# A change to a kernel

A Trainium2 kernel in raw Bass. Each change is traced through the code before it is run; then its result is given, and at the end why.

## The inputs

From the reference program:

~~~python
kernel_name = 'mk_xattn_ffn_d1_seqx_r8_4f8848'
~~~

The reference program's inputs, by name, type and shape:

~~~text
x: float32 [4, 256, 256]
ctx_1024: float32 [4, 256, 128]
L0_xattn_in_proj_w: float32 [256, 128]
L0_xattn_conv_w: float32 [256, 4]
L0_xattn_conv_b: float32 [256]
L0_xattn_x_proj_w: float32 [40, 256]
L0_xattn_dt_proj_w: float32 [256, 8]
L0_xattn_dt_proj_b: float32 [256]
L0_xattn_A_log: float32 [256, 16]
L0_xattn_D: float32 [256]
L0_ffn_sw1: float32 [2, 256, 176]
L0_ffn_sb1: float32 [2, 176]
L0_ffn_sw2: float32 [2, 176, 256]
L0_ffn_sb2: float32 [2, 256]
L0_ffn_rw1: float32 [32, 256, 176]
L0_ffn_rb1: float32 [32, 176]
L0_ffn_rw2: float32 [32, 176, 256]
L0_ffn_rb2: float32 [32, 256]
L0_ffn_router_w: float32 [256, 32]
L0_ffn_router_b: float32 [32]
~~~

## The kernel

This version passes the check below. Parts that the changes do not touch are left out, as marked.

~~~python
from contextlib import ExitStack
import concourse.bass as bass
from concourse import mybir
F32 = mybir.dt.float32
F32R = mybir.dt.float32r
BF16 = mybir.dt.bfloat16
ALU = mybir.AluOpType
ACT = mybir.ActivationFunctionType
AX = mybir.AxisListType
P = 128
B, L, DX = 4, 256, 256
DC_IN = 128
KD = DX // P
NS, DR, KC = 16, 8, 4
NR, NSH, HID, TOPK = 32, 2, 176, 6
NT_S = -(-NSH * HID // P)
NT_R = NR * HID // P
NT = NT_S + NT_R
PAIRS = [[0, 1], [2]] + [[t, t + 1] for t in range(NT_S, NT, 2)]
NP = len(PAIRS)
NPR = NT_R // 2
NC = NS // 2
GROW = 16
GEXP = P // GROW
NG = NR // GEXP
NPART = HID // GROW
NBC = 2 * NS
NXA = NBC + DR
EPS = 1e-5
LOWEST = -3.0e38
HUGE = 3.0e38
WCH = 4
NW = -(-NT // WCH)
WRING = 4
BRING = 4
PAR = {}
# ... lines 37 to 41 left out
NPAR = _at
NPAR_EARLY = PAR["cb"][1]
ZB = 4
SKEW = 3
RING = 6
B2_AT = 4
SINGLE0 = NP - NPR
BURING = 4
UNITS = [(("bu", _c, _k), max(2 * _c + _k - 1, 0)) for _c in range(NC) for _k in range(KD)]
for _c in range(NC):
    for _k in range(KD):
        _u = 2 * _c + _k
        UNITS += [(("decay", _c, _k), max(_u - 1, 0)), (("scan", _c, _k), _u),
                  (("prod", _c, _k), _u), (("fold", _c, _k), _u)]
ZGATE = [("stats", 2), ("rs1", 3), ("nb1", 4), ("zz", 5), ("ez1", 6), ("ez2", 7), ("ez3", 8), ("zmul", 10)]
BACK = [("yfold", 16), ("x1", 17), ("x1s", 18), ("mean", 19), ("centre", 19), ("sq", 19), ("sqs", 19), ("var", 20), ("r2", 20), ("norm", 20), ("logits", 21),
        ("xh", 21), ("xl", 21), ("top", 21), ("ex", 22), ("gates", 22), ("turn", 23)]
THIS = UNITS + ZGATE + BACK
NEXT = [("xin", 14), ("cv0", 15), (("taps", 1, KC), 16), ("econv", 17), ("uclip", 17), ("usig", 18), ("u", 19), ("xall", 20),
        ("dtl", 21), ("dt", 21), ("sp", 22), ("over", 22), ("delta", 23)]
BEHIND = ("var", "logits", "xall", "dt", "turn")
HEAD = [(("warm", None, 11), 0), ("xin", 0), (("warm", None, 16), 0), ("cv0", 0), (("taps", 1, KC), 0), (("warm", "conv_done", 6), 0), ("econv", 0), ("uclip", 0),
        (("warm", "uclip_done", 8), 0), ("usig", 0), ("w1h", 0), ("w1l", 0), (("warm", "usig_done", 4), 0), ("u", 0), ("stats", 0), ("xall", 0),
        ("dtl", 0), ("w1h", 0), ("w1l", 0), ("dt", 0), ("sp", 0), ("over", 0), ("rs1", 0), ("w1h", 0), ("delta", 0), ("nb1", 0)]
HEAD += [(("bu", 0, _k), 0) for _k in range(KD)]
for _c in range(NC):
    HEAD += [(("decay", _c, _k), 0) for _k in range(KD)]
    HEAD += [(("bu", _c + 1, _k), 0) for _k in range(KD)] if _c + 1 < NC else []
    HEAD += [("w1l", 0)] if _c in (1, 3, 5, 6, 7) else []
    HEAD += [(n, 0) for n in ((), (), ("zz",), ("ez1",), ("ez2",), ("ez3",), ("zmul",), ())[_c]]
    HEAD += [("w1h", 0)] if _c in (1, 2, 4, 5) else []
    HEAD += [("xin", 1), ("cv0", 1)] if _c == NC - 1 else []
    for _k in range(KD):
        HEAD += [(("scan", _c, _k), 0), (("prod", _c, _k), 0)]
    HEAD += [(("sum", _c - 1), 0)] if _c else []
HEAD += [("w1h", 0), ("w1l", 0), (("warm", None, 12), 0), (("sum", NC - 1), 0), ("w1h", 0), ("w1l", 0), ("w1h", 0), ("w1l", 0),
         (("taps", 1, 2), 1), (("warm", None, 22), 0), ("w1h", 0), ("x1", 0), ("mean", 0), (("warm", None, 13), 0), (("taps", 2, 3), 1),
         ("centre", 0), ("sq", 0), ("w1l", 0), (("taps", 3, KC), 1), ("var", 0), ("econv", 1), ("uclip", 1), ("r2", 0),
         (("warm", None, 31), 0), ("norm", 0), ("usig", 1), ("xh", 0), ("logits", 0), ("w1h", 0), ("w1l", 0), ("u", 1), ("xl", 0),
         ("top", 0), ("ex", 0), ("xall", 1), ("gates", 0), ("dtl", 1)]
OPEN = [[("dt", 1), ("sp", 1), ("over", 1), ("delta", 1)],
        [("spread", 0), ("turn", 0)],
        [("acc_free", 0)] +
        [(n, 1) for n in (("bu", 0, 0), ("decay", 0, 0), ("bu", 0, 1), ("decay", 0, 1), ("bu", 1, 0), ("scan", 0, 0), ("prod", 0, 0),
                          ("decay", 1, 0), ("bu", 1, 1), ("scan", 0, 1), ("prod", 0, 1), ("decay", 1, 1), ("scan", 1, 0),
                          ("prod", 1, 0), ("fold", 1, 0), "stats")]]
SPLIT = []
BIG = 2.0 ** 63
def xattn_ffn_kernel(nc: bass.Bass, xT_d, xr_d, ctx_d, par_d, small_d, w1_d, w2_d, bc_d, gates_d, out_d):
    ctx = ExitStack()
    with ctx:
        def sb(name, shape, dt=F32):
            return ctx.enter_context(nc.sbuf_tensor(name, shape, dt))
        def ps(name, shape, dt=F32):
            return ctx.enter_context(nc.psum_tensor(name, shape, dt))
        def sem(name):
            return ctx.enter_context(nc.semaphore(name))
# ... lines 99 to 102 left out
        w1h = sb("w1h", [P, NT, KD * P], F32R)
        w1l = sb("w1l", [P, NT, KD * P], F32R)
        w2 = sb("w2", [P, RING, 2, DX])
        with nc.sbuf_tensor("bt", [P, BRING, 2, L], F32) as bt, nc.sbuf_tensor("ct", [P, BRING, 2, L], F32) as ct:
# ... lines 107 to 111 left out
        def pv(name):
            return par[:, PAR[name][0]:PAR[name][1]]
        win, cb, dtb, dd, rb, b1, ident = (pv(n) for n in ("win", "cb", "dtb", "dd", "rb", "b1", "ident"))
# ... lines 115 to 126 left out
        rs1 = sb("rs1", [P, KD])
        nb1 = sb("nb1", [P, KD])
        cv = sb("cv", [P, KD, L])
        e1 = sb("e1", [P, KD, L])
        u = sb("u", [P, KD, L])
        xd = sb("xd", [NXA, L])
        delta = sb("delta", [P, KD, L])
        du = sb("du", [P, KD, L])
# ... lines 135 to 139 left out
        dtl = xd[NBC:NXA, :]
        sp, ez = e1, cv
        y = pr[:, :, 0:L]
        xs, sq = ya[:, :, L:2 * L], y
        wide = ya[:, :, 0:L]
        x1s, sqs = ya[:, 0, 0:L], ya[:, 1, 0:L]
        r2, n1, n2 = pr[:, 0, L:2 * L], pr[:, 1, L:2 * L], pr[:, 0, 0:L]
        xh = sb("xh", [P, 2, KD, L], F32R)
        xl = sb("xl", [P, 2, KD, L], F32R)
# ... lines 149 to 164 left out
        acc = ps("acc", [P, KD, L])
        dA = [ps(f"dA{k}", [P, 2, L]) for k in range(KD)]
        xdt, xc = dA
# ... lines 168 to 171 left out
        ld_w1 = [sem(f"ld_w1_{i}") for i in range(WRING)]
        ld_b = [sem(f"ld_b_{i}") for i in range(BRING)]
        ld_c = [sem(f"ld_c_{i}") for i in range(BRING)]
        ld_w2 = [sem(f"ld_w2_{i}") for i in range(RING)]
        ld_g = [sem(f"ld_g_{i}") for i in range(2)]
        w1h_done, w1l_done = sem("w1h_done"), sem("w1l_done")
        dve_front_step, dve_z_step, dve_back_step, dve_router_step = (sem(n) for n in ("dve_front_step", "dve_z_step",
                                                                                        "dve_back_step",
                                                                                        "dve_router_step"))
        act_front_step, act_z_step = sem("act_front_step"), sem("act_z_step")
        aexp_done, aneg_done, const_done = sem("aexp_done"), sem("aneg_done"), sem("const_done")
        names = ["xin_done", "conv_done", "econv_done", "u_done", "xall_done", "dtl_done", "bc_spilled", "dt_done", "abs_done", "wide_done", "half_done", "half_added", "spread_done",
                 "v_done", "sp_done", "delta_done", "zz_done", "ez_done", "zmul_done", "bu_done", "da_ready",
                 "scan_done", "prod_done", "y_folded", "x1_done", "x1_halved", "sq_halved", "xs_done", "mean_done", "sq_done", "xc_done", "var_done", "r2_done",
                 "xh_done", "xl_done", "logits_done", "nm_done", "ex_done", "g34_done", "turned", "gates_done",
                 "z_ready", "relu_done", "hg_done", "ot_done", "stored", "spilled", "lnvar_done", "aggr_done", "rs1_done", "nb1_done",
                 "cv0_done", "y_added", "uclip_done", "usig_done", "hh_done", "hl_done", "w2h_done", "w2l_done",
                 "l2_done", "ones_done"]
        S = {n: sem(n) for n in names}
        block = ctx.enter_context(nc.Block())
        def wait_w2(eng, b, p):
            eng.wait_ge(ld_w2[p % RING], b * (16 * NP // RING) + 16 * (p // RING + 1))
        def wait_bc(eng, ld, b, c):
            eng.wait_ge(ld[c % BRING], b * (16 * NC // BRING) + 16 * (c // BRING + 1))
        def flat(t):
            return t[:, :, :].rearrange("p a b -> p (a b)")
        class Steps:
            def __init__(self, eng, s, per):
                self.eng, self.s, self.n, self.per, self.base = eng, s, per, per, 0
            def start(self, b):
                assert self.n == self.per, self.n
                self.n, self.base = 0, b * self.per
            def did(self, ins):
                ins.then_inc(self.s, 1)
                self.n += 1
            def wait(self):
                self.eng.wait_ge(self.s, self.base + self.n)
            def then(self, ins):
                self.did(ins)
                self.wait()
        def run(eng, pair, step):
            def beside(b, p, this=True, later=True):
                return ([(n, b + 1) for n, at in THIS if this and at == p] +
                        [(n, b + 2) for n, at in NEXT if later and at == p])
# ... lines 216 to 230 left out
        def before(b, p, d):
            return (b, p - d) if p >= d else (b - 1, p - d + NP)
        def exists(b, p, d):
            return not (type(b) is int and b == 0 and p < d)
        def split(b, p):
            return p in SPLIT or (type(b) is int and b == B - 1)
        def nth_split(b, p):
            return b * len(SPLIT) + sum(split(b, q) for q in range(p + 1))
        def final_batch(b):
            return type(b) is int and b == B - 1
        def total(b, k):
            return dA[0][:, 0, :] if k and final_batch(b) else acc[:, k, :]
        def first(b):
            return type(b) is int and b == 0
        def xin(b):
            return z[ZB - 1] if type(b) is int and b == 1 else misc
        def newton(b):
            return (z[1][:, 0, :], z[2][:, 0, :]) if first(b) else (n1, n2)
        def products(b, c):
            return (pr, ya)[c % 2] if first(b) else (pr if c else ya)
        @block.sync
        def _(eng):
            eng.dma_start(par[:, 0:NPAR_EARLY], par_d[:, 0:NPAR_EARLY]).then_inc(ld_early, 16)
            eng.dma_start(ctxT[:, 0], ctx_d[:, 0]).then_inc(ld_early, 16)
            eng.dma_start(xr[:, 0], xr_d[:, 0]).then_inc(ld_xr, 16)
            eng.dma_start(par[:, NPAR_EARLY:], par_d[:, NPAR_EARLY:]).then_inc(ld_par, 16)
# ... lines 257 to 259 left out
            def load_w1(i):
                a, e = i * WCH, min(NT, (i + 1) * WCH)
                if i >= WRING:
                    eng.wait_ge(w1l_done, i - WRING + 1)
                eng.dma_start(stage[:, i % WRING, 0:(e - a) * KD * P].rearrange("p (t m) -> p t m", m=KD * P),
                              w1_d[:, a:e, :]).then_inc(ld_w1[i % WRING], 16)
            def spill_bc(b):
                eng.wait_ge(S["dtl_done"], b + 1)
                eng.dma_start(bc_d[b % 2], xd[0:NBC, :]).then_inc(S["bc_spilled"], 16)
            def load_bc(b, c):
                if b * NC + c >= BRING:
                    eng.wait_ge(S["prod_done"], (b * NC + c - BRING + 1) * KD)
                else:
                    eng.wait_ge(S["bc_spilled"], 16)
                if c == 0:
                    eng.wait_ge(S["bc_spilled"], 16 * b + 16)
                for row, dst, ld in ((2 * c, bt, ld_b), (NS + 2 * c, ct, ld_c)):
                    eng.dma_start(dst[:, c % BRING], bc_d[b % 2, row:row + 2, :].rearrange(
                        "(o n) l -> o n l", o=1).broadcast_to([P, 2, L])).then_inc(ld[c % BRING], 16)
            def load_w2(p):
                t, n = PAIRS[p][0], len(PAIRS[p])
                eng.dma_start(w2[:, p % RING, 0:n, :], w2_d[:, t:t + n, :]).then_inc(ld_w2[p % RING], 16)
            def load_xr(b):
                eng.dma_start(xr[:, b % 2], xr_d[:, b]).then_inc(ld_xr, 16)
            def store(b):
                eng.wait_ge(S["ot_done"], b + 2)
                eng.dma_start(out_d[:, :, b, :], x1[:, b % 2]).then_inc(S["stored"], 16)
            def next_w2(b, p):
                eng.wait_ge(S["l2_done"], b * NP + p + 1)
                load_w2((p + RING) % NP)
            def load_gates(b, half):
                for g in (2 * half, 2 * half + 1):
                    eng.dma_start(gt[:, g, :], gates_d[b % 2, g * GEXP:(g + 1) * GEXP, :].rearrange(
                        "(e o) l -> e o l", o=1).broadcast_to([GEXP, GROW, L])).then_inc(ld_g[half], 16)
            for i in range(3):
                load_w1(i)
            eng.dma_start(ctxT[:, 1], ctx_d[:, 1]).then_inc(ld_ctx, 16)
            spill_bc(0)
            load_bc(0, 0)
            load_bc(0, 1)
            load_w1(3)
            load_bc(0, 2)
            load_bc(0, 3)
            load_w1(4)
            load_w1(5)
            load_bc(0, 4)
            load_bc(0, 5)
            load_w1(6)
            load_bc(0, 6)
            load_w1(7)
            load_bc(0, 7)
            for p in range(RING):
                load_w2(p)
# ... lines 313 to 318 left out
            for b in range(B):
# ... lines 320 to 327 left out
                for p in range(NP):
# ... lines 329 to 346 left out
                    if p == 6 and b == 0:
                        eng.wait_ge(S["xin_done"], 2)
                        for f in range(2, B):
                            eng.dma_start(ctxT[:, f % 2], ctx_d[:, f]).then_inc(ld_ctx, 16)
# ... lines 351 to 353 left out
                    elif b:
                        next_w2(b - 1, p - SKEW + NP)
            eng.wait_ge(S["half_added"], 1)
            eng.dma_start(out_d[:, 0, B - 1, :], x1[:, (B - 1) % 2, 0, :]).then_inc(S["stored"], 16)
            eng.wait_ge(S["ot_done"], B + 1)
# ... lines 359 to 361 left out
        def _(pe):
            def sum_states(c):
                for k in range(KD):
                    for j in range(2):
                        if j == 0:
                            pe.wait_ge(S["prod_done"], c * KD + k + 1)
                        mm = pe.matmul(acc[:, k, :], ident, (pr, ya)[c % 2][:, k, j * L:(j + 1) * L],
                                       start=c + k + j == 0, stop=c == NC - 1 and j == 1, skip_group_check=True)
                mm.then_inc(S["y_added"], 1)
            def step(name, b):
                if name[0] == "sum":
# ... lines 373 to 379 left out
                elif name == "xin":
# ... lines 381 to 387 left out
                    for k in range(KD):
                        mm = pe.matmul(xin(b)[:, k, :], win[:, k * P:(k + 1) * P], ctxT[:, b % 2, :], start=True, stop=True)
                    mm.then_inc(S["xin_done"], 1)
                elif name == "xall":
                    if first(b):
                        pe.wait_ge(ld_par, 32)
                    else:
                        pe.wait_ge(S["prod_done"], b * NC * KD)
                    pe.wait_ge(S["u_done"], b + 1)
                    for k in range(KD):
                        mm = pe.matmul(xdt[0:NXA, 0, :], xall[:, k, :], u[:, k, :], start=k == 0, stop=k == KD - 1)
                    mm.then_inc(S["xall_done"], 1)
                elif name == "dt":
                    pe.wait_ge(S["dtl_done"], b + 1)
                    for k in range(KD):
                        mm = pe.matmul(xdt[:, k, :], dtw[:, k * P:(k + 1) * P], dtl, start=True, stop=True)
                    mm.then_inc(S["dt_done"], 1)
                elif name == "mean":
                    if first(b):
                        pe.wait_ge(const_done, 3)
                    if first(b):
                        pe.wait_ge(S["x1_done"], 1)
                        for k in range(KD):
                            mm = pe.matmul(misc[:, 0, :], meanw[:], x1[:, 0, k, :], start=k == 0, stop=k == KD - 1)
                    else:
                        pe.wait_ge(S["x1_halved"], b)
                        mm = pe.matmul(misc[:, 0, :], meanw[:], x1s, start=True, stop=True)
                    mm.then_inc(S["mean_done"], 1)
                elif name == "var":
                    if first(b):
                        pe.wait_ge(S["sq_done"], 1)
                        for k in range(KD):
                            mm = pe.matmul(misc[:, 0, :], meanw[:], sq[:, k, :], start=k == 0, stop=k == KD - 1)
                    else:
                        pe.wait_ge(S["sq_halved"], b)
                        mm = pe.matmul(misc[:, 0, :], meanw[:], sqs, start=True, stop=True)
                    mm.then_inc(S["var_done"], 1)
                elif name == "spread":
                    pe.wait_ge(S["wide_done"], 1)
                    for g in range(2):
                        for t in range(2):
                            mm = pe.matmul(acc[:, g, t * P:(t + 1) * P], wide[:, t, g * P:(g + 1) * P], ident,
                                           start=True, stop=True)
                    mm.then_inc(S["spread_done"], 1)
                elif name == "acc_free":
                    pe.wait_ge(ld_g[0], 32)
                elif name == "turn":
                    pe.wait_ge(S["g34_done"], b + 1)
                    for t in range(2):
                        mm = pe.matmul(misc[0:NR + NSH, 1, t * P:(t + 1) * P], g34[:, t, :], ident, start=True, stop=True)
                    mm.then_inc(S["turned"], 1)
                elif name == "logits":
                    pe.wait_ge(S["xs_done"], b + 1)
                    for t in range(2):
                        for k in range(KD):
                            mm = pe.matmul(misc[:, t, 0:NR], xs[:, k, t * P:(t + 1) * P], rw[:, k, :],
                                           start=k == 0, stop=k == KD - 1)
                    mm.then_inc(S["logits_done"], 1)
            def second_layer(b, p):
                if split(b, p):
# ... lines 448 to 457 left out
                for i, k in order:
# ... lines 459 to 465 left out
                        for n, (weights, h) in enumerate(parts):
# ... lines 467 to 469 left out
                            if last and final_batch(b) and k == 0:
                                mm.then_inc(S["half_done"], 1)
                mm.then_inc(S["l2_done"], 1)
                if p == B2_AT:
                    for k in range(KD):
                        pe.matmul(total(b, k), b2x[:, k * P:(k + 1) * P], gT[:], start=False, stop=False,
                                  skip_group_check=True)
            def pair(b, p, beside):
# ... lines 478 to 481 left out
                for i, t in enumerate(PAIRS[p]):
                    if t % WCH == 0:
                        pe.wait_ge(w1l_done, t // WCH + 1)
                    for k in range(KD):
# ... lines 486 to 489 left out
                        mm = pe.matmul(z[p % ZB][:, i, :], w1h[:, t, one], xh_, start=False, stop=k == KD - 1)
                mm.then_inc(S["z_ready"], 1)
                for name, at in beside:
                    if name not in BEHIND:
# ... lines 494 to 503 left out
        def _(act):
# ... lines 505 to 507 left out
            def split_w1(n):
                for i in todo[:n]:
                    a, e = i * WCH, min(NT, (i + 1) * WCH)
                    act.wait_ge(ld_w1[i % WRING], 16 * (i // WRING + 1))
                    act.activation(w1h[:, a:e, :].rearrange("p t m -> p (t m)"), stage[:, i % WRING, 0:(e - a) * KD * P],
                                   ACT.Copy).then_inc(w1h_done, 1)
                del todo[:n]
            def step(name, b):
                if name == "cv0":
                    fr.start(b)
                    if first(b):
                        act.wait_ge(ld_early, 32)
                    else:
                        act.wait_ge(S["zmul_done" if type(b) is int and b == 1 else "ez_done"], b)
                    act.wait_ge(S["xin_done"], b + 1)
                    for k in range(KD):
                        ins = act.activation(cv[:, k, :], xin(b)[:, k, :], ACT.Identity, scale=cw[:, k, KC - 1:KC],
                                             bias=cb[:, k:k + 1])
                    ins.then_inc(S["cv0_done"], 1)
                elif name == "econv":
                    act.wait_ge(S["conv_done"], b + 1)
                    act.activation(e1[:], cv[:], ACT.Exp, scale=-1.0).then_inc(S["econv_done"], 1)
                elif name == "usig":
                    if first(b):
                        act.wait_ge(ld_par, 32)
                        act.activation(aneg[:], pv("alog"), ACT.Exp).then_inc(aexp_done, 1)
                    act.wait_ge(S["uclip_done"], b + 1)
                    fr.then(act.activation(e1[:], e1[:], ACT.Ln))
                    act.activation(e1[:], e1[:], ACT.Exp, scale=-1.0).then_inc(S["usig_done"], 1)
                elif name == "dtl":
                    act.wait_ge(S["xall_done"], b + 1)
                    if not first(b):
                        act.wait_ge(S["bc_spilled"], 16 * b)
                        act.wait_ge(S["dt_done"], b)
                    act.activation(xd[:], xdt[0:NXA, 0, :], ACT.Copy).then_inc(S["dtl_done"], 1)
                elif name == "sp":
                    act.wait_ge(S["dt_done"], b + 1)
                    for k in range(KD):
                        ins = act.activation(sp[:, k, :], xdt[:, k, :], ACT.Abs, bias=dtb[:, k:k + 1])
                    ins.then_inc(S["abs_done"], 1)
                    act.wait_ge(S["abs_done"], b + 1)
                    fr.then(act.activation(sp[:], sp[:], ACT.Exp, scale=-1.0))
                    act.activation(sp[:], sp[:], ACT.Ln, bias=1.0).then_inc(S["sp_done"], 1)
                elif name[0] == "decay":
                    c, k = name[1:]
                    if c:
                        act.wait_ge(S["prod_done"], (b * NC + c - 1) * KD + k + 1)
                    else:
                        act.wait_ge(S["delta_done"], b + 1)
                        if first(b):
                            act.wait_ge(aneg_done, 1)
                            act.wait_ge(const_done, 3)
                    act.activation(dA[k][:, :, 0:1], zeros, ACT.Copy)
                    for j in range(2):
                        n = k * NS + 2 * c + j
                        ins = act.activation(dA[k][:, j, 1:L], delta[:, k, 1:L], ACT.Exp,
                                             scale=aneg[:, n:n + 1])
                    ins.then_inc(S["da_ready"], 1)
                elif name == "w1h":
                    split_w1(1)
                elif name == "rs1":
                    zs.start(b)
                    act.wait_ge(S["aggr_done"], b + 1)
                    zs.then(act.activation(rs1[:], mv[:, :, 1], ACT.Ln, bias=epsc[:]))
                    act.activation(rs1[:], rs1[:], ACT.Exp, scale=-0.5).then_inc(S["rs1_done"], 1)
                elif name == "zz":
                    act.wait_ge(S["nb1_done"], b + 1)
                    for k in range(KD):
                        ins = act.activation(sz[:, k, :], xr[:, b % 2, k, :], ACT.Identity, scale=rs1[:, k:k + 1],
                                             bias=nb1[:, k:k + 1])
                    ins.then_inc(S["zz_done"], 1)
                elif name == "ez1":
                    act.wait_ge(S["zz_done"], b + 1)
                    act.wait_ge(S["u_done"], b + 1)
                    zs.did(act.activation(ez[:], sz[:], ACT.Exp, scale=-1.0))
                elif name == "ez2":
                    zs.wait()
                    zs.did(act.activation(ez[:], ez[:], ACT.Ln, bias=1.0))
                elif name == "ez3":
                    zs.wait()
                    act.activation(ez[:] if first(b) else misc[:], ez[:], ACT.Exp, scale=-1.0).then_inc(S["ez_done"], 1)
                elif name == "sq":
                    act.wait_ge(S["xc_done"], b + 1)
                    act.activation(sq, xc[:], ACT.Square).then_inc(S["sq_done"], 1)
                elif name == "r2":
                    act.wait_ge(S["var_done"], b + 1)
                    act.activation(r2, misc[:, 0, :], ACT.Ln, bias=epsc[:]).then_inc(S["lnvar_done"], 1)
                    act.wait_ge(S["lnvar_done"], b + 1)
                    act.activation(r2, r2, ACT.Exp, scale=-0.5).then_inc(S["r2_done"], 1)
                elif name == "xh":
                    act.wait_ge(S["xs_done"], b + 1)
                    act.activation(xh[:, b % 2], xs, ACT.Copy).then_inc(S["xh_done"], 1)
                elif name == "spread":
                    act.wait_ge(S["spread_done"], 1)
                    act.activation(gt[:, 0:2, :], acc[:], ACT.Copy).then_inc(ld_g[0], 32)
                elif name == "turn":
                    act.wait_ge(S["turned"], b + 1)
                    act.activation(gT[:], misc[0:NR + NSH, 1, :], ACT.Copy).then_inc(S["gates_done"], 1)
                elif name == "ex":
                    act.wait_ge(S["nm_done"], b + 1)
# ... lines 608 to 610 left out
            def pair(b, p, beside):
# ... lines 612 to 617 left out
                if split(b, p):
                    n = len(PAIRS[p])
                    wait_w2(act, b, p)
                    act.activation(w2h[:, p % 4, 0:n, :], w2[:, p % RING, 0:n, :], ACT.Copy).then_inc(S["w2h_done"], 1)
                for name, at in beside:
                    step(name, at)
            def upper_h(b, p):
                n = len(PAIRS[p])
                act.wait_ge(S["hg_done"], b * NP + p + 1)
                act.activation(hh[:, p % SKEW, 0:n], hg[:, p % 4, 0:n], ACT.Copy).then_inc(S["hh_done"], 1)
            run(act, pair, step)
            act.wait_ge(S["l2_done"], B * NP - SKEW)
            upper_h(B - 1, NP - 1)
        @block.vector
        def _(dve):
# ... lines 633 to 640 left out
            def step(name, b):
                if name[0] == "taps":
                    if name[1] == 1:
                        fr.start(b)
                        if first(b):
                            dve.wait_ge(ld_early, 32)
                        dve.wait_ge(S["xin_done"], b + 1)
                        dve.wait_ge(S["cv0_done"], b + 1)
                    for s in range(*name[1:]):
                        if s > 1:
                            fr.wait()
                        for k in range(KD):
                            ins = dve.scalar_tensor_tensor(cv[:, k, s:], xin(b)[:, k, 0:L - s],
                                                           cw[:, k, KC - 1 - s:KC - s], cv[:, k, s:],
                                                           ALU.mult, ALU.add)
                            if s < KC - 1:
                                fr.did(ins)
                    if name[2] == KC:
                        ins.then_inc(S["conv_done"], 1)
                elif name == "uclip":
                    dve.wait_ge(S["econv_done"], b + 1)
                    dve.tensor_scalar(e1[:], e1[:], BIG, 1.0, ALU.min, ALU.add).then_inc(S["uclip_done"], 1)
                elif name == "u":
                    if first(b):
                        dve.wait_ge(ld_par, 32)
                        dve.wait_ge(aexp_done, 1)
                        dve.tensor_scalar(aneg[:], aneg[:], -1.0, None, ALU.mult).then_inc(aneg_done, 1)
                    dve.wait_ge(S["usig_done"], b + 1)
                    dve.tensor_tensor(u[:], cv[:], e1[:], ALU.mult).then_inc(S["u_done"], 1)
                elif name == "over":
                    dve.wait_ge(S["abs_done"], b + 1)
                    for k in range(KD):
                        fr.did(dve.tensor_scalar(xdt[:, k, :], xdt[:, k, :], dtb[:, k:k + 1], 0.0, ALU.add, ALU.max))
                elif name == "delta":
                    dve.wait_ge(S["sp_done"], b + 1)
                    fr.wait()
                    fr.then(dve.tensor_tensor(delta[:], xdt[:], sp[:], ALU.add))
                    dve.tensor_tensor(du[:], delta[:], u[:], ALU.mult).then_inc(S["delta_done"], 1)
                elif name[0] == "scan":
                    c, k = name[1:]
                    nth = (b * NC + c) * KD + k + 1
                    dve.wait_ge(S["bu_done"], nth)
                    dve.wait_ge(S["da_ready"], nth)
                    dve.tensor_tensor_scan(flat(dA[k]), flat(dA[k]), bu[:, (c * KD + k) % BURING, :], 0.0, ALU.mult,
                                           ALU.add).then_inc(S["scan_done"], 1)
                elif name[0] == "prod":
                    c, k = name[1:]
                    wait_bc(dve, ld_c, b, c)
                    if c > 1:
                        if first(b):
                            dve.wait_ge(S["y_added"], c - 1)
                        else:
                            dve.wait_ge(S["y_folded"], ((b - 1) * NC + c - 2) * KD + k + 1)
                    if type(b) is int and (b, c) == (1, 0):
                        dve.wait_ge(S["spread_done"], 1)
                    dve.wait_ge(S["scan_done"], (b * NC + c) * KD + k + 1)
                    dve.tensor_tensor(products(b, c)[:, k, :], flat(dA[k]), flat(ct[:, c % BRING]),
                                      ALU.mult).then_inc(S["prod_done"], 1)
                elif name == "stats":
                    zs.start(b)
# ... lines 701 to 708 left out
                elif name == "nb1":
                    dve.wait_ge(S["rs1_done"], b + 1)
                    dve.scalar_tensor_tensor(nb1[:], mv[:, :, 0], -1.0, rs1[:], ALU.mult,
                                             ALU.mult).then_inc(S["nb1_done"], 1)
                elif name == "zmul" and not first(b):
                    dve.wait_ge(S["ez_done"], b + 1)
                    dve.tensor_tensor(sz[:], sz[:], misc[:], ALU.mult).then_inc(S["zmul_done"], 1)
                elif name == "x1":
                    bk.start(b)
# ... lines 718 to 728 left out
                    bk.then(dve.tensor_tensor(xc[:], xc[:], sz[:], ALU.mult))
                    dve.tensor_tensor(x1[:, b % 2], xc[:], x1[:, b % 2], ALU.add).then_inc(S["x1_done"], 1)
                elif name == "centre":
                    dve.wait_ge(S["mean_done"], b + 1)
                    dve.tensor_tensor(xc[:], x1[:, b % 2], misc[:, 0:1, :].broadcast_to([P, KD, L]),
                                      ALU.subtract).then_inc(S["xc_done"], 1)
                elif name == "norm":
# ... lines 736 to 741 left out
                    dve.tensor_tensor(xs, xc[:], n2.rearrange("p (o l) -> p o l", o=1).broadcast_to([P, KD, L]),
                                      ALU.mult).then_inc(S["xs_done"], 1)
                elif name == "xl":
                    dve.wait_ge(S["xh_done"], b + 1)
                    dve.tensor_tensor(xl[:, b % 2], xs, xh[:, b % 2].bitcast(F32), ALU.subtract).then_inc(S["xl_done"], 1)
                elif name == "top":
                    own.start(b)
# ... lines 749 to 754 left out
                    own.wait()
                    dve.tensor_scalar(nm[:], m8[:, :, 0], -1.0, None, ALU.mult).then_inc(S["nm_done"], 1)
                elif name == "gates":
                    own.then(dve.memset(m8[:, :, TOPK:8], LOWEST))
# ... lines 759 to 767 left out
                    if first(b):
                        for t in range(2):
                            ins = dve.tensor_scalar(wide[:, t, :].rearrange("p (e o) -> p e o", o=GROW),
                                                    em[:, t, 0:2 * GEXP].rearrange("p (e o) -> p e o", o=1).broadcast_to(
                                                        [P, 2 * GEXP, GROW]), rsm[:, t:t + 1], None, ALU.mult)
                        ins.then_inc(S["wide_done"], 1)
                    for t in range(2):
                        ins = dve.tensor_scalar(g34[:, t, 0:NR], em[:, t, :], rsm[:, t:t + 1], None, ALU.mult)
# ... lines 776 to 792 left out
            def lower_h(b, p):
                n = len(PAIRS[p])
                dve.wait_ge(S["hh_done"], nth_split(b, p))
                dve.tensor_tensor(hl[:, p % SKEW, 0:n], hg[:, p % 4, 0:n], hh[:, p % SKEW, 0:n].bitcast(F32),
                                  ALU.subtract).then_inc(S["hl_done"], 1)
            def final(b):
                dve.wait_ge(S["l2_done"], b * NP + NP)
                dve.tensor_tensor(x1[:, b % 2], acc[:], x1[:, b % 2], ALU.add).then_inc(S["ot_done"], 1)
            run(dve, pair, step)
            dve.wait_ge(S["l2_done"], B * NP - SKEW)
            lower_h(B - 1, NP - 1)
            e = (B - 1) % 2
            dve.wait_ge(S["half_done"], 1)
            dve.tensor_tensor(x1[:, e, 0, :], total(B - 1, 0), x1[:, e, 0, :], ALU.add).then_inc(S["half_added"], 1)
            dve.wait_ge(S["l2_done"], B * NP)
            dve.tensor_tensor(x1[:, e, 1, :], total(B - 1, 1), x1[:, e, 1, :], ALU.add).then_inc(S["ot_done"], 1)
        @block.gpsimd
        def _(pool):
            todo = list(range(NW))
            def split_w1(n):
                for i in todo[:n]:
                    a, e = i * WCH, min(NT, (i + 1) * WCH)
                    pool.wait_ge(w1h_done, i + 1)
                    pool.tensor_tensor(w1l[:, a:e, :].rearrange("p t m -> p (t m)"),
                                       stage[:, i % WRING, 0:(e - a) * KD * P],
                                       w1h[:, a:e, :].rearrange("p t m -> p (t m)").bitcast(F32),
                                       ALU.subtract).then_inc(w1l_done, 1)
                del todo[:n]
            def step(name, b):
                if name == "w1l":
                    split_w1(1)
                elif name == "zmul" and first(b):
                    pool.wait_ge(S["ez_done"], 1)
                    pool.tensor_tensor(sz[:], sz[:], ez[:], ALU.mult).then_inc(S["zmul_done"], 1)
                elif name[0] == "bu":
                    c, k = name[1:]
                    r = (c * KD + k) % BURING
                    if c == 0:
                        pool.wait_ge(S["delta_done"], b + 1)
                    if c * KD + k >= BURING or not first(b):
                        pool.wait_ge(S["scan_done"], (b * NC + c) * KD + k + 1 - BURING)
                    wait_bc(pool, ld_b, b, c)
                    pool.tensor_tensor(bu[:, r, :].rearrange("p (j l) -> p j l", j=2), bt[:, c % BRING],
                                       du[:, k:k + 1, :].broadcast_to([P, 2, L]), ALU.mult).then_inc(S["bu_done"], 1)
                elif name[0] == "fold":
                    c, k = name[1:]
                    if c:
                        pool.wait_ge(S["prod_done"], (b * NC + c) * KD + k + 1)
                        if c > 1:
                            pool.wait_ge(S["y_folded"], ((b - 1) * NC + c - 2) * KD + k + 1)
                        pool.tensor_tensor(ya[:, k, :], ya[:, k, :], pr[:, k, :], ALU.add).then_inc(S["y_folded"], 1)
                elif name == "yfold":
                    for k in range(KD):
                        pool.wait_ge(S["y_folded"], ((b - 1) * NC + NC - 2) * KD + k + 1)
                        pool.tensor_tensor(y[:, k, :], ya[:, k, 0:L], ya[:, k, L:2 * L],
                                           ALU.add).then_inc(S["y_folded"], 1)
                elif name == "x1s":
                    pool.wait_ge(S["y_folded"], b * NC * KD)
                    pool.wait_ge(S["x1_done"], b + 1)
                    pool.tensor_tensor(x1s, x1[:, b % 2, 0, :], x1[:, b % 2, 1, :], ALU.add).then_inc(S["x1_halved"], 1)
                elif name == "sqs":
                    pool.wait_ge(S["sq_done"], b + 1)
                    pool.tensor_tensor(sqs, sq[:, 0, :], sq[:, 1, :], ALU.add).then_inc(S["sq_halved"], 1)
            def pair(b, p, beside):
                for name, at in beside:
                    step(name, at)
                if split(b, p):
                    n = len(PAIRS[p])
                    pool.wait_ge(S["w2h_done"], nth_split(b, p))
                    pool.tensor_tensor(w2l[:, p % 4, 0:n, :], w2[:, p % RING, 0:n, :],
                                       w2h[:, p % 4, 0:n, :].bitcast(F32), ALU.subtract).then_inc(S["w2l_done"], 1)
            run(pool, pair, step)
def kernel(**inputs):
# ... lines 866 to 868 left out
    def get(n):
        return np.asarray(inputs[n])
    def halves(a):
        return a.reshape((KD, P) + a.shape[1:]).swapaxes(0, 1)
# ... lines 873 to 893 left out
    def put(name, a):
        par[:, PAR[name][0]:PAR[name][1]] = a.reshape(P, -1)
# ... lines 896 to 921 left out
    args = [nc.dram_tensor(k, a.shape, mybir.dt.from_np(a.dtype), kind="ExternalInput").ap() for k, a in arrays.items()]
    out = nc.dram_tensor("out_0", (P, KD, B, L), F32, kind="ExternalOutput").ap()
    bc = nc.dram_tensor("bc", (2, 2 * NS, L), F32).ap()
    gates = nc.dram_tensor("gates", (2, NR, L), F32).ap()
# ... lines 926 to 930 left out
~~~

## The check

Each version is built for the chip and then run in the instruction-level simulator with its race detector on. The run must end, and the outputs must be finite and agree with the reference within bounds. A version can fail by a data race, a semaphore race, a deadlock, NaN or inf, wrong values, a read of memory that it has not written, or a refusal by the build. The simulator fills memory that was never written with NaN and refuses most reads of bytes that still belong to an earlier tile.

## Change 1, to the kernel above

~~~diff
--- before.py
+++ after.py
@@ -62,22 +62,24 @@
 BEHIND = ("var", "logits", "xall", "dt", "turn")
 HEAD = [(("warm", None, 11), 0), ("xin", 0), (("warm", None, 16), 0), ("cv0", 0), (("taps", 1, KC), 0), (("warm", "conv_done", 6), 0), ("econv", 0), ("uclip", 0),
         (("warm", "uclip_done", 8), 0), ("usig", 0), ("w1h", 0), ("w1l", 0), (("warm", "usig_done", 4), 0), ("u", 0), ("stats", 0), ("xall", 0),
-        ("dtl", 0), ("w1h", 0), ("w1l", 0), ("dt", 0), ("sp", 0), ("over", 0), ("rs1", 0), ("w1h", 0), ("delta", 0), ("nb1", 0)]
+        ("dtl", 0), ("w1h", 0), ("w1l", 0), ("dt", 0), ("rows", 0), ("sp", 0), ("over", 0), ("bt0", 0), ("delta", 0)]
 HEAD += [(("bu", 0, _k), 0) for _k in range(KD)]
 for _c in range(NC):
     HEAD += [(("decay", _c, _k), 0) for _k in range(KD)]
     HEAD += [(("bu", _c + 1, _k), 0) for _k in range(KD)] if _c + 1 < NC else []
     HEAD += [("w1l", 0)] if _c in (1, 3, 5, 6, 7) else []
-    HEAD += [(n, 0) for n in ((), (), ("zz",), ("ez1",), ("ez2",), ("ez3",), ("zmul",), ())[_c]]
-    HEAD += [("w1h", 0)] if _c in (1, 2, 4, 5) else []
+    HEAD += [(n, 0) for n in (("ct0", "rs1"), ("nb1",), ("zz",), ("ez1",), ("ez2",), ("ez3",), ("zmul",), ())[_c]]
+    HEAD += [("w1h", 0)] if _c in (0, 1, 2, 4, 5) else []
+    HEAD += [(("warm", None, 9), 0)] if _c > 4 else []
     HEAD += [("xin", 1), ("cv0", 1)] if _c == NC - 1 else []
     for _k in range(KD):
         HEAD += [(("scan", _c, _k), 0), (("prod", _c, _k), 0)]
     HEAD += [(("sum", _c - 1), 0)] if _c else []
 HEAD += [("w1h", 0), ("w1l", 0), (("warm", None, 12), 0), (("sum", NC - 1), 0), ("w1h", 0), ("w1l", 0), ("w1h", 0), ("w1l", 0),
          (("taps", 1, 2), 1), (("warm", None, 22), 0), ("w1h", 0), ("x1", 0), ("mean", 0), (("warm", None, 13), 0), (("taps", 2, 3), 1),
-         ("centre", 0), ("sq", 0), ("w1l", 0), (("taps", 3, KC), 1), ("var", 0), ("econv", 1), ("uclip", 1), ("r2", 0),
-         (("warm", None, 31), 0), ("norm", 0), ("usig", 1), ("xh", 0), ("logits", 0), ("w1h", 0), ("w1l", 0), ("u", 1), ("xl", 0),
+         ("centre", 0), ("sq", 0), ("w1l", 0), (("taps", 3, KC), 1), ("var", 0), ("econv", 1), ("w1h", 0), ("w1l", 0),
+         ("uclip", 1), ("r2", 0),
+         (("warm", None, 31), 0), ("norm", 0), ("usig", 1), ("xh", 0), ("logits", 0), ("u", 1), ("xl", 0),
          ("top", 0), ("ex", 0), ("xall", 1), ("gates", 0), ("dtl", 1)]
 OPEN = [[("dt", 1), ("sp", 1), ("over", 1), ("delta", 1)],
         [("spread", 0), ("turn", 0)],
@@ -180,7 +182,7 @@
                                                                                         "dve_router_step"))
         act_front_step, act_z_step = sem("act_front_step"), sem("act_z_step")
         aexp_done, aneg_done, const_done = sem("aexp_done"), sem("aneg_done"), sem("const_done")
-        names = ["xin_done", "conv_done", "econv_done", "u_done", "xall_done", "dtl_done", "bc_spilled", "dt_done", "abs_done", "wide_done", "half_done", "half_added", "spread_done",
+        names = ["xin_done", "conv_done", "econv_done", "u_done", "xall_done", "dtl_done", "bc_spilled", "dt_done", "abs_done", "rows_done", "delta0_done", "du0_done", "wide_done", "half_done", "half_added", "spread_done",
                  "v_done", "sp_done", "delta_done", "zz_done", "ez_done", "zmul_done", "bu_done", "da_ready",
                  "scan_done", "prod_done", "y_folded", "x1_done", "x1_halved", "sq_halved", "xs_done", "mean_done", "sq_done", "xc_done", "var_done", "r2_done",
                  "xh_done", "xl_done", "logits_done", "nm_done", "ex_done", "g34_done", "turned", "gates_done",
@@ -244,6 +246,8 @@
             return type(b) is int and b == 0
         def xin(b):
             return z[ZB - 1] if type(b) is int and b == 1 else misc
+        def e_of(b):
+            return acc if type(b) is int and b == 1 else e1
         def newton(b):
             return (z[1][:, 0, :], z[2][:, 0, :]) if first(b) else (n1, n2)
         def products(b, c):
@@ -295,7 +299,6 @@
                 load_w1(i)
             eng.dma_start(ctxT[:, 1], ctx_d[:, 1]).then_inc(ld_ctx, 16)
             spill_bc(0)
-            load_bc(0, 0)
             load_bc(0, 1)
             load_w1(3)
             load_bc(0, 2)
@@ -397,6 +400,12 @@
                     for k in range(KD):
                         mm = pe.matmul(xdt[0:NXA, 0, :], xall[:, k, :], u[:, k, :], start=k == 0, stop=k == KD - 1)
                     mm.then_inc(S["xall_done"], 1)
+                elif name == "rows":
+                    for row, bank in ((0, z[1]), (NS, z[2])):
+                        for j in range(2):
+                            mm = pe.matmul(bank[:, j, :], ident[0:NBC, row + j:row + j + 1].broadcast_to([NBC, P]), xd[0:NBC, :],
+                                           start=True, stop=True)
+                        mm.then_inc(S["rows_done"], 1)
                 elif name == "dt":
                     pe.wait_ge(S["dtl_done"], b + 1)
                     for k in range(KD):
@@ -424,6 +433,7 @@
                     mm.then_inc(S["var_done"], 1)
                 elif name == "spread":
                     pe.wait_ge(S["wide_done"], 1)
+                    pe.wait_ge(S["usig_done"], 2)
                     for g in range(2):
                         for t in range(2):
                             mm = pe.matmul(acc[:, g, t * P:(t + 1) * P], wide[:, t, g * P:(g + 1) * P], ident,
@@ -526,13 +536,13 @@
                     ins.then_inc(S["cv0_done"], 1)
                 elif name == "econv":
                     act.wait_ge(S["conv_done"], b + 1)
-                    act.activation(e1[:], cv[:], ACT.Exp, scale=-1.0).then_inc(S["econv_done"], 1)
+                    act.activation(e_of(b)[:], cv[:], ACT.Exp, scale=-1.0).then_inc(S["econv_done"], 1)
                 elif name == "usig":
                     if first(b):
                         act.wait_ge(ld_par, 32)
                         act.activation(aneg[:], pv("alog"), ACT.Exp).then_inc(aexp_done, 1)
                     act.wait_ge(S["uclip_done"], b + 1)
-                    fr.then(act.activation(e1[:], e1[:], ACT.Ln))
+                    fr.then(act.activation(e1[:], e_of(b)[:], ACT.Ln))
                     act.activation(e1[:], e1[:], ACT.Exp, scale=-1.0).then_inc(S["usig_done"], 1)
                 elif name == "dtl":
                     act.wait_ge(S["xall_done"], b + 1)
@@ -553,7 +563,10 @@
                     if c:
                         act.wait_ge(S["prod_done"], (b * NC + c - 1) * KD + k + 1)
                     else:
-                        act.wait_ge(S["delta_done"], b + 1)
+                        if first(b) and k == 0:
+                            act.wait_ge(S["du0_done"], 1)
+                        else:
+                            act.wait_ge(S["delta_done"], b + 1)
                         if first(b):
                             act.wait_ge(aneg_done, 1)
                             act.wait_ge(const_done, 3)
@@ -565,6 +578,12 @@
                     ins.then_inc(S["da_ready"], 1)
                 elif name == "w1h":
                     split_w1(1)
+                elif name == "bt0":
+                    act.wait_ge(S["rows_done"], 1)
+                    act.activation(bt[:, 0], z[1][:], ACT.Copy).then_inc(ld_b[0], 16)
+                elif name == "ct0":
+                    act.wait_ge(S["rows_done"], 2)
+                    act.activation(ct[:, 0], z[2][:], ACT.Copy).then_inc(ld_c[0], 16)
                 elif name == "rs1":
                     zs.start(b)
                     act.wait_ge(S["aggr_done"], b + 1)
@@ -659,7 +678,7 @@
                         ins.then_inc(S["conv_done"], 1)
                 elif name == "uclip":
                     dve.wait_ge(S["econv_done"], b + 1)
-                    dve.tensor_scalar(e1[:], e1[:], BIG, 1.0, ALU.min, ALU.add).then_inc(S["uclip_done"], 1)
+                    dve.tensor_scalar(e_of(b)[:], e_of(b)[:], BIG, 1.0, ALU.min, ALU.add).then_inc(S["uclip_done"], 1)
                 elif name == "u":
                     if first(b):
                         dve.wait_ge(ld_par, 32)
@@ -674,8 +693,15 @@
                 elif name == "delta":
                     dve.wait_ge(S["sp_done"], b + 1)
                     fr.wait()
-                    fr.then(dve.tensor_tensor(delta[:], xdt[:], sp[:], ALU.add))
-                    dve.tensor_tensor(du[:], delta[:], u[:], ALU.mult).then_inc(S["delta_done"], 1)
+                    if first(b):
+                        dve.tensor_tensor(delta[:, 0, :], xdt[:, 0, :], sp[:, 0, :], ALU.add).then_inc(S["delta0_done"], 1)
+                        dve.wait_ge(S["delta0_done"], 1)
+                        dve.tensor_tensor(du[:, 0, :], delta[:, 0, :], u[:, 0, :], ALU.mult).then_inc(S["du0_done"], 1)
+                        fr.then(dve.tensor_tensor(delta[:, 1, :], xdt[:, 1, :], sp[:, 1, :], ALU.add))
+                        dve.tensor_tensor(du[:, 1, :], delta[:, 1, :], u[:, 1, :], ALU.mult).then_inc(S["delta_done"], 1)
+                    else:
+                        fr.then(dve.tensor_tensor(delta[:], xdt[:], sp[:], ALU.add))
+                        dve.tensor_tensor(du[:], delta[:], u[:], ALU.mult).then_inc(S["delta_done"], 1)
                 elif name[0] == "scan":
                     c, k = name[1:]
                     nth = (b * NC + c) * KD + k + 1
@@ -828,7 +854,7 @@
                     c, k = name[1:]
                     r = (c * KD + k) % BURING
                     if c == 0:
-                        pool.wait_ge(S["delta_done"], b + 1)
+                        pool.wait_ge(S["du0_done" if first(b) and k == 0 else "delta_done"], 1 if first(b) and k == 0 else b + 1)
                     if c * KD + k >= BURING or not first(b):
                         pool.wait_ge(S["scan_done"], (b * NC + c) * KD + k + 1 - BURING)
                     wait_bc(pool, ld_b, b, c)
~~~

### Trace

1. The diff, in order.
- HEAD: adds `("rows", 0)`, `("bt0", 0)`, `"ct0"` and warm-ups for `_c > 4`. It moves `rs1`, `nb1` and two `w1h` entries, and moves the last `w1h`/`w1l` pair ahead of `uclip` 1.
- `names`: adds `rows_done`, `delta0_done`, `du0_done`.
- `e_of(b)`: `acc` for b = 1, else `e1`.
- Sync queue: `load_bc(0, 0)` is removed.
- PE: `rows` writes `z[1]` and `z[2]` from `ident` and `xd`; `spread` gains a wait on `usig_done` 2.
- ACT: `econv` and `usig` use `e_of`; `decay` (0,0) of batch 0 waits `du0_done`; `bt0`/`ct0` copy `z[1]`/`z[2]` into `bt[:, 0]`/`ct[:, 0]`.
- DVE: `uclip` uses `e_of`; `delta` of batch 0 is cut into two k halves.
- Pool: `bu` (0,0) of batch 0 waits `du0_done`.

2. `w1h`/`w1l` order. NT_S = 3 and NT_R = 44, so NT = 47 and NW = 12. ACT entries before: 3 + 4 + 5 = 12; after: 2 + 5 + 5 = 12. Chunk 2 now splits at `_c` = 0, and Pool takes it at `_c` = 1, waiting `w1h_done` 3. Chunk 3 splits at `_c` = 1 and needs `load_w1(3)`, which sits behind the `bc_spilled` wait only. Chunk 6 splits at `_c` = 5; its load needs `w1l_done` 3 and, ahead of it on the queue, `prod_done` 4, both reached earlier. Chunk 11 needs `w1l_done` 8, and Pool's chunk 7 comes before it. The sync lines 313 to 318 are left out, so the order of the late loads is not seen; no printed line gives a cycle.

3. `rs1` and `nb1`. ACT runs `decay` (0,0), (0,1), `ct0`, then `rs1`, which waits `aggr_done`. DVE's `stats` precedes `delta`. DVE's `nb1` now stands before scan (1,0) and waits `rs1_done`; ACT reaches `rs1` without needing a product. `zz` at `_c` = 2 waits `nb1_done`. No cycle.

4. `rows` operands. `xd[0:NBC, :]` is 32 partitions by 256; the weights are `ident[0:32, row+j]` broadcast to 32 by 128, so each product places row `row + j` on all 128 partitions: rows 0, 1 for `bt`, 16, 17 for `ct`, the rows the removed DMA fetched. `xd` is written by `dtl`; `rows` has no wait of its own, but the `dt` step ahead of it on PE waits `dtl_done` 1. `ident` lies in the later part of `par`, and PE passed `ld_par` 32 in `xall`. Each output half is 256 fp32 columns of one bank. The second `start=True` clears written-bits but not data, as the Trainium skill's PSUM page states, and nothing accumulates there. These operands are sound.

5. Does ACT read `z[1]` while PE writes it? `rows_done` reaches 1 only with the second product of `z[1]`; PE then works in `z[2]`, another bank. `ct0` waits for 2. The warm-up output is in a left-out part of `step`, so its bank is not judged.

6. `ld_b[0]` and `ld_c[0]`. `bt0` and `ct0` give 16 each, meeting `16 * (0 // 4 + 1)`. The next source is `load_bc(0, 4)`, which waits `prod_done` 2. Those products follow the scans, which follow both `bu` of c = 0 and their waits on `ld_b[0]`, and themselves waited on `ld_c[0]`. Two increment sources therefore never compete for one wait. `load_bc(0, 1)` still waits `bc_spilled` 16, so the removed block takes no needed wait with it.

7. `acc` as scratch for batch 1. `econv` 1 waits `conv_done` 2, produced by DVE taps placed after `x1` 0 on DVE, whose printed chain ends in `bk.then(...)`. `uclip` waits `econv_done` 2; the Ln waits `uclip_done` 2; `fr.then` waits the Ln before `usig_done` 2. `spread` waits `usig_done` 2 before PE writes `acc`. The lines of `x1` that read `acc` are left out; the printed order is consistent. The Ln's write to `e1` follows `delta` 0's read of `sp` through `uclip_done` 2.

8. The split `delta`. DVE in batch 0 issues:
 - `delta[:, 0, :]` from `xdt[:, 0, :]` and `sp[:, 0, :]`, increments `delta0_done`, waits for it;
 - `du[:, 0, :]`, increments `du0_done`;
 - `fr.then(dve.tensor_tensor(delta[:, 1, :], xdt[:, 1, :], sp[:, 1, :], ALU.add))`;
 - `du[:, 1, :]`, increments `delta_done`.
 Pool's `bu` (0,0) reads only `du[:, 0]` and is served by `du0_done`; `bu` (0,1) waits `delta_done` 1. Those reads are covered.

9. What else does `du0_done` release? ACT's `decay` (0,0) reads `delta[:, 0, 1:L]`, already complete. Its outputs are `dA[0][:, :, 0:1]` and `dA[0][:, j, 1:L]` for j = 0, 1. The allocation gives `dA = [ps(f"dA{k}", [P, 2, L]) ...]` and `xdt, xc = dA`, so `xdt` is `dA[0]`. The zero copy writes columns 0 and 256 of that bank; the exponentials write 1 to 255 and 257 to 511. `xdt[:, 1, :]` is columns 256 to 511.

10. Is DVE's read of `xdt[:, 1, :]` ordered before those writes? It is issued after the instruction that raises `du0_done` to 1, so that value says nothing about it. ACT's other waits, `aneg_done` 1 and `const_done` 3, concern earlier work. `bt0`, just ahead on ACT, waits only `rows_done` 1 from PE. `da_ready` and `scan_done` act later. The old wait `delta_done` 1 came after the full read of `xdt`; it remains only for k = 1, which writes `dA[1]`. The suspicion stands: ACT's write and DVE's read of the same bytes have no edge. The PSUM page also makes ACT and DVE use of one bank and quadrant at once a collision, even at disjoint columns.

11. Could the values be wrong as well? If ACT wins, `delta[:, 1]` takes zeros or decays in place of dt values. That is a consequence of the same missing edge, and the detector meets the unordered pair first.

12. Weighing. The ring counts, the broadcast rows and the `acc` scratch hold on the printed lines. The early release of `decay` (0,0) overwrites `xdt[:, 1, :]` while DVE's second half still has to read it, and it is unordered on every schedule. The forecast is a data race in `dA[0]` at the start of batch 0.

Verdict before the run: it fails with a data race (chance of passing: 6 in 100).

### Result

The version failed with a data race.

~~~text
PsumBankConflict: PSUM bank conflict (core 0): Activation WRITE(dA0) and the earlier DVE READ(dA0) both use PSUM bank 5, partitions 0-31, and nothing orders them: the earlier instruction is DVE instruction #25 and engine Activation is only synchronized with DVE instructions through #24.
Prior Instruction I-3307 : DVE TensorTensor out=[dt.float32@delta_set+256:[[512, 128], [1, 256]]] in=[dt.float32@dA0_set+256:[[512, 128], [1, 256]], dt.float32@e1_set+256:[[512, 128], [1, 256]]] op=AluOpType.add  update:S[dve_front_step]++1
Current Instruction I-2461 : ACT Activation wait:S[const_done]>=3 out=[dt.float32@dA0_set:[[512, 128], [256, 2]]] in=[dt.float32@zeros_set:[[2, 128], [1, 2]], 0, 1, 0] func=ActivationFunctionType.Copy 
~~~

## Trying a fix

Step 10 found it: DVE instruction #25 reads `xdt[:, 1, :]` (`dA0_set+256`), while `du0_done` orders Activation only through #24. The zero copy of `decay` (0,0) writes columns 0 and 256. The read must finish before `du0_done`; moving it there keeps both early releases.

~~~diff
--- before.py
+++ after.py
@@ -696,7 +696,7 @@
                     if first(b):
                         dve.tensor_tensor(delta[:, 0, :], xdt[:, 0, :], sp[:, 0, :], ALU.add).then_inc(S["delta0_done"], 1)
+                        fr.then(dve.tensor_tensor(delta[:, 1, :], xdt[:, 1, :], sp[:, 1, :], ALU.add))
                         dve.wait_ge(S["delta0_done"], 1)
                         dve.tensor_tensor(du[:, 0, :], delta[:, 0, :], u[:, 0, :], ALU.mult).then_inc(S["du0_done"], 1)
-                        fr.then(dve.tensor_tensor(delta[:, 1, :], xdt[:, 1, :], sp[:, 1, :], ALU.add))
                         dve.tensor_tensor(du[:, 1, :], delta[:, 1, :], u[:, 1, :], ALU.mult).then_inc(S["delta_done"], 1)
                     else:
~~~

`fr.then` completes the second read of `xdt` before DVE issues the product that raises `du0_done`, so `decay` (0,0) follows both reads. The wait on `delta0_done` still covers `delta[:, 0, :]`. All semaphore counts stay equal and no cycle appears. The remaining risk is a fault hidden by the first one in left-out lines, such as the bank of the added warm-ups or the use of `acc` in `x1`. Chance of passing: 86 in 100.

The patched version passed the check.

The run confirms the cause: the reordered `delta` passes, though the patched version was not run on a chip. It is a cure by order. It gives up part of the split: Pool's `bu` (0,0) reads only `du[:, 0]`, yet `du0_done` now follows the second add as well. Both releases still precede `du[:, 1, :]`. No other printed wait needs mending, and the one hunk was tested alone.

## Why change 1 failed

A semaphore orders only what completed before its increment. The released instruction's outputs count as much as its inputs, and here an output shares a tensor with a source of a later DVE add. Before the change, `delta_done` came after the whole read of `xdt` and protected it. The rule comes from the code and the message.

A chip would be exposed: the PSUM page of the Trainium skill gives an error notification and mostly wrong data for the colliding read, while a write that collides only with a read landed intact.

The trace in hindsight. The forecast was right, by the real cause; steps 9 and 10 decided it.

False words: step 1, "two `w1h` entries" besides the last pair; only one moved, the third of the opening list to `_c` = 0. Step 2, "behind the `bc_spilled` wait only"; `spill_bc` also puts `dtl_done` 1 ahead of `load_w1(3)`. Step 7, "printed chain ends in `bk.then(...)`"; the add with `x1_done` follows it.

Step 4's place of `ident` in `par` rests on the left-out layout of `PAR`, step 5's "another bank" on the left-out allocation of `z`, step 7 partly on the left-out lines of `x1`. The pass of the patched version, which keeps those parts, settles for the checker the doubts on `rows`, the `w1h` order and `acc` as scratch.

To carry over. When a wait is moved to an earlier semaphore because one half of the data is ready, list every tensor the released instruction writes, aliases included. Check that each other access to those bytes, and each access by another engine to the same PSUM bank and quadrant, is still ordered against that instruction.
